# A change to a kernel

A Trainium2 kernel in raw Bass. Each change is traced through the code before it is run; then its result is given, and at the end why.

## The inputs

From the reference program:

~~~python
kernel_name = 'mk_flamingo_gated_d2_seqx_r4_58bd3a'
~~~

The reference program's inputs, by name, type and shape:

~~~text
x: float32 [8, 100, 512]
ctx_2048: float32 [8, 361, 512]
g_xattn: float32 [2]
g_ffn: float32 [2]
L0_xattn_wq: float32 [512, 2048]
L0_xattn_wk: float32 [512, 512]
L0_xattn_wv: float32 [512, 512]
L0_xattn_wo: float32 [2048, 512]
L0_xattn_wk_ctx: float32 [512, 512]
L0_xattn_wv_ctx: float32 [512, 512]
L0_xattn_q_norm_w: float32 [128]
L0_xattn_k_norm_w: float32 [128]
L0_ffn_w_fc: float32 [1280, 512]
L0_ffn_w_proj: float32 [512, 1280]
L1_xattn_Wq: float32 [512, 512]
L1_xattn_bq: float32 [512]
L1_xattn_Wkv: float32 [512, 1024]
L1_xattn_bkv: float32 [1024]
L1_xattn_Wp: float32 [512, 512]
L1_xattn_bp: float32 [512]
L1_ffn_gate_w: float32 [16, 512]
L1_ffn_w1: float32 [16, 512, 352]
L1_ffn_w2: float32 [16, 352, 512]
L1_ffn_sw1: float32 [1, 512, 352]
L1_ffn_sw2: float32 [1, 352, 512]
~~~

## The kernel

This version passes the check below. Parts that the changes do not touch are left out, as marked.

~~~python
from contextlib import ExitStack
# ... lines 2 to 7 stand in the diff
AX = mybir.AxisListType.X
NB, T, D = 8, 100, 512
SC = 361
KC = D // 128
CROWS = (128, 128, 105)
NC = len(CROWS)
COFF = (0, 128, 256)
HQ, HKV, HD = 16, 4, 128
REP = HQ // HKV
KEYS0 = SC + T
ROWS0 = CROWS + (T,)
OFF0 = COFF + (SC,)
EPS_LN, EPS_RMS = 1e-5, 1e-6
NEG = -1e30
FH = 1280
FC = FH // 128
HALF = NB // 2
H1, D1 = 16, 32
KEYS1 = NB * SC
MAGIC = 12582912.0
# ... lines 28 to 36 stand in the diff
                            pattern=[[-1, 128]], channel_multiplier=1).then_inc(done_sem, 1)
def layer0_attention(nc, env, x, ctxT, wq, wk, wv, wo, wkc, wvc, qw, kw, cos, sin, gates):
    X, ident, gate = env["X"], env["ident"], env["gate"]
    with ExitStack() as ctx:
        def sb(name, shape, dt=F32):
            return ctx.enter_context(nc.sbuf_tensor("a_" + name, shape, dt))
        def ps(name, shape, dt=F32):
            return ctx.enter_context(nc.psum_tensor("a_" + name, shape, dt))
        def sem(name):
            return ctx.enter_context(nc.semaphore("a_" + name))
        wq_sb = sb("wq", [128, KC, HQ * HD])
        wk_sb, wv_sb = sb("wk", [128, KC, HKV * HD]), sb("wv", [128, KC, HKV * HD])
        wkc_sb, wvc_sb = sb("wkc", [128, KC, HKV * HD]), sb("wvc", [128, KC, HKV * HD])
        wo_sb = sb("wo", [128, HQ, D])
        ctx_sb = sb("ctx", [128, KC, SC])
        xn, xnT = sb("xn", [T, D]), sb("xnT", [128, KC, T])
        stats, mv = sb("stats", [T, 6]), sb("mv", [T, NB, 2])
        std, rstd = sb("std", [T, NB, 1]), sb("rstd", [T, NB, 1])
        eps_ln, eps_rms = sb("eps_ln", [128, 1]), sb("eps_rms", [128, 1])
        cos_sb, sin_sb = sb("cos", [T, HD]), sb("sin", [T, HD])
        qw_sb, kw_sb = sb("qw", [T, HD]), sb("kw", [128, HD])
        qcos, qsin = sb("qcos", [T, HD]), sb("qsin", [T, HD])
        kcos, ksin = sb("kcos", [T, HD]), sb("ksin", [T, HD])
        sq = sb("sq", [128, 2, 512])
        t1, t2 = sb("t1", [T, 512]), sb("t2", [T, 512])
        qr = sb("qr", [T, HQ * HD])
        kr = sb("kr", [128, 4, HKV * HD])
        qss, kss = sb("qss", [T, HQ]), sb("kss", [128, 4 * HKV])
        qsr, ksr = sb("qsr", [T, HQ]), sb("ksr", [128, 4 * HKV])
        qscale, nqscale = sb("qscale", [T, HQ]), sb("nqscale", [T, HQ])
        kscale = sb("kscale", [128, 4 * HKV])
        qT = sb("qT", [128, HQ, T])
        kT = sb("kT", [128, HKV, KEYS0])
        v_sb = sb("v", [128, 4, HKV * HD])
        identb, mask = sb("identb", [T, T], BF16), sb("mask", [T, T], BF16)
        mx, nm = sb("mx", [T, HQ]), sb("nm", [T, HQ])
        den, rden = sb("den", [T, HQ]), sb("rden", [T, HQ])
# ... lines 74 to 80 left out
        pV, pY = ps("pV", [128, 512]), ps("pY", [128, 512])
        x_in, wkc_in, wq_in, wk_in, wv_in, wvc_in, wo_in, small_in = (
            sem(n) for n in ("x_in", "wkc_in", "wq_in", "wk_in", "wv_in", "wvc_in", "wo_in", "small_in"))
        ctx_in = sem("ctx_in")
        const_ready, mask_ready = sem("const_ready"), sem("mask_ready")
        table_ready = sem("table_ready")
        var_ready, std_ready, xn_ready = sem("var_ready"), sem("std_ready"), sem("xn_ready")
        piece_full = sem("piece_full")
        piece_dve = sem("piece_dve")
        piece_act = sem("piece_act")
        turn_full = sem("turn_full")
        turn_free = sem("turn_free")
        sqrt_done, k_scaled = sem("sqrt_done"), sem("k_scaled")
        s_full, nm_ready = sem("s_full"), sem("nm_ready")
        exp_done = sem("exp_done")
        p_ready = sem("p_ready")
        pv_full = sem("pv_full")
        av_done = sem("av_done")
        y_full, y_done = sem("y_full"), sem("y_done")
        gate_ready = sem("gate_ready")
        PIECES, DVEP, ACTP, TURNS = 13, 9, 12, 24
        XT, Q0, KS, K0, VS, V0 = 0, 1, 5, 6, 9, 10
        SLOT = {0: XT, 1: 1, 3: 2, 5: 3, 7: 4, 9: 5, 11: 6, 13: 7, 15: 8}
        block = ctx.enter_context(nc.Block())
        @block.sync
        def _(sp):
            sp.dma_start(X[0:T], x.rearrange("b p d -> p b d")).then_inc(x_in, 16)
            sp.dma_start(ctx_sb[:], ctxT[0]).then_inc(ctx_in, 16)
            for dst, src in ((cos_sb, cos), (sin_sb, sin), (qw_sb, qw.partition_broadcast(T)),
                             (kw_sb, kw.partition_broadcast(128)), (g_sb, gates.partition_broadcast(128))):
                sp.dma_start(dst[:], src).then_inc(small_in, 16)
            for dst, src, done in ((wq_sb, wq, wq_in), (wk_sb, wk, wk_in), (wkc_sb, wkc, wkc_in),
                                   (wv_sb, wv, wv_in), (wvc_sb, wvc, wvc_in), (wo_sb, wo, wo_in)):
                sp.dma_start(dst[:], src.rearrange("(c p) n -> p c n", p=128)).then_inc(done, 16)
            with sp.Fori(1, NB) as b:
                sp.wait_ge(piece_full, PIECES * b)
# ... lines 117 to 123 stand in the diff
            nc.gpsimd.affine_select(out=mask[:], in_=mask[:], compare_op=ALU.is_ge, fill=NEG, base=0,
                                    pattern=[[-1, T]], channel_multiplier=1)
            nc.gpsimd.affine_select(out=identb[:], in_=identb[:], compare_op=ALU.not_equal, fill=1.0, base=0,
                                    pattern=[[-1, T]], channel_multiplier=1).then_inc(mask_ready, 1)
        @block.tensor
        def _(pe):
            def piece(u, j, first=False):
                if j >= 2:
                    before, w = j - 2, u
                else:
                    before, w = PIECES - 1 - j, None if first else u - 1
                    assert (PIECES - 1) % 2 == 0
                    before = {0: 12, 1: 11}[j]
                if w is not None:
                    if before <= K0 + 2:
                        pe.wait_ge(piece_dve, DVEP * w + before + 1)
                    if before >= 1:
                        pe.wait_ge(piece_act, ACTP * w + before)
                out = pR[j % 2]
                if j == XT:
                    pe.wait_ge(xn_ready, u + 1)
                    for c in range(KC):
                        mm = nc.tensor.transpose(out[:, c * T:(c + 1) * T], xn[:, c * 128:(c + 1) * 128],
                                                 ident[0:T, 0:T])
                    mm.then_inc(piece_full, 1)
                    return
                if j <= KS or j == VS:
                    pe.wait_ge(piece_dve, DVEP * u + XT + 1)
                    n, lhs = T, [xnT[:, c, :] for c in range(KC)]
                else:
                    k = j - (K0 if j < VS else V0)
                    pe.wait_ge(ctx_in, 16 * (u + 1))
                    n, lhs = CROWS[k], [ctx_sb[:, c, COFF[k]:COFF[k] + CROWS[k]] for c in range(KC)]
                if j < KS:
                    pe.wait_ge(wq_in, 16)
                    rhs = [wq_sb[:, c, (j - 1) * 512:j * 512] for c in range(KC)]
                else:
                    w_sb, w_in = ((wk_sb, wk_in) if j == KS else (wkc_sb, wkc_in) if j < VS else
                                  (wv_sb, wv_in) if j == VS else (wvc_sb, wvc_in))
                    pe.wait_ge(w_in, 16)
# ... lines 164 to 167 left out
            def turns_and_values(b):
                pe.wait_ge(piece_dve, DVEP * b + KS)
                for g in range(HKV):
                    pe.wait_ge(turn_free, TURNS * b + g + 1)
                    for r in range(REP):
                        h = REP * g + r
                        mm = nc.tensor.transpose(pT[g % 2][:, r * T:(r + 1) * T], qr[:, h * HD:(h + 1) * HD],
                                                 ident[0:T, 0:T])
# ... lines 176 to 179 left out
                for g in range(HKV):
                    pe.wait_ge(turn_free, TURNS * b + 4 + g + 1)
                    for c in range(4):
                        n = ROWS0[c]
                        mm = nc.tensor.transpose(pT[g % 2][:, OFF0[c]:OFF0[c] + n], kr[0:n, c, g * HD:(g + 1) * HD],
                                                 ident[0:n, 0:n])
# ... lines 186 to 193 left out
            def turn_probs(b, h):
                pe.wait_ge(p_ready, HQ * b + h + 1)
                pe.wait_ge(turn_free, TURNS * b + 8 + h + 1)
                for c in range(4):
                    n = ROWS0[c]
                    mm = nc.tensor.transpose(pT[h % 2][0:n, c * T:(c + 1) * T], P[:, h % 3, OFF0[c]:OFF0[c] + n],
                                             ident[0:T, 0:T])
# ... lines 201 to 219 left out
            def batch(b, more):
                turns_and_values(b)
                for i in range(HQ + 5):
                    if i < HQ:
                        scores(b, i)
                    if more and i in SLOT:
# ... lines 226 to 232 left out
            pe.sem_inc(pv_full, 2)
            pe.wait_ge(const_ready, 1)
# ... lines 235 to 241 left out
        def _(act):
# ... lines 243 to 249 left out
            def batch(b, more):
                for g in range(HKV):
                    act.wait_ge(turn_full, TURNS * b + g + 1)
                    nc.scalar.copy(qT[:, REP * g:REP * (g + 1), :],
# ... lines 254 to 257 left out
                for j in range(VS, VS + 4):
# ... lines 259 to 261 left out
                    nc.scalar.copy(v_sb[0:n, c, :], pR[j % 2][0:n, :]).then_inc(piece_act, 1)
                for g in range(HKV):
                    act.wait_ge(turn_full, TURNS * b + 4 + g + 1)
                    nc.scalar.copy(kT[:, g, :], pT[g % 2][:, 0:KEYS0]).then_inc(turn_free, 1)
                for i in range(HQ + 2):
# ... lines 267 to 270 left out
                    if more and SLOT.get(i, XT) != XT:
                        squares(b + 1, SLOT[i])
                    if i >= 2:
# ... lines 274 to 277 left out
                        nc.scalar.copy(PTs[:, h // REP % 2, :, h % REP * T:(h % REP + 1) * T],
                                       pT[h % 2][:, 0:4 * T].rearrange("p (c t) -> p c t", c=4)).then_inc(turn_free, 1)
            act.sem_inc(turn_free, 2)
            act.sem_inc(exp_done, 2)
# ... lines 282 to 291 left out
        def _(dve):
            def normalise(b):
                nc.vector.tensor_scalar(xn[:], X[0:T, b, :], mv[:, b, 0:1], rstd[:, b, :], ALU.subtract, ALU.mult)\
# ... lines 295 to 329 left out
            def batch(b, more):
# ... lines 331 to 343 left out
                if more:
                    normalise(b + 1)
                dve.drain()
                for i in range(HQ + 5):
# ... lines 348 to 360 left out
                    if more and i in SLOT:
# ... lines 362 to 374 left out
            dve.sem_inc(av_done, 1)
            dve.sem_inc(y_done, 1)
# ... lines 377 to 383 left out
            dve.sem_inc(gate_ready, 1)
# ... lines 385 to 395 left out
            dve.sem_inc(var_ready, 1)
# ... lines 397 to 406 left out
def layer0_ffn(nc, env, w_fcT, w_projT):
    X, ident, gate = env["X"], env["ident"], env["gate"]
    N = HALF * T
    with ExitStack() as ctx:
        def sb(name, shape, dt=F32):
            return ctx.enter_context(nc.sbuf_tensor("b_" + name, shape, dt))
        def ps(name, shape, dt=F32):
            return ctx.enter_context(nc.psum_tensor("b_" + name, shape, dt))
        def sem(name):
            return ctx.enter_context(nc.semaphore("b_" + name))
        wf, wp = sb("wf", [128, KC * FH]), sb("wp", [128, FC * D])
        below = sb("below", [128, KC * FH], BF16)
        qf, qp = sb("qf", [128, KC, FH], BF16), sb("qp", [128, FC, D], BF16)
# ... lines 420 to 424 left out
        xn = sb("xn", [T, 2, D])
        xrest = sb("xrest", [128, 2, KC * T])
        xp = sb("xp", [128, 3, KC, NB * T], BF16)
        relu, hid, rest = sb("relu", [128, 2, N]), sb("hid", [128, 2, N]), sb("rest", [128, 2, N])
        hp = sb("hp", [128, 3, FC, N], BF16)
        pX = [ps(f"pX{i}", [128, 512]) for i in range(2)]
        pH = [ps(f"pH{i}", [128, 512]) for i in range(2)]
        pO = [ps(f"pO{i}", [128, 512]) for i in range(2)]
        pM = ps("pM", [128, 512])
        w_in = [sem("wf_in"), sem("wp_in")]
# ... lines 435 to 446 left out
        def _(sp):
            for i, (dst, src) in enumerate(((wf, w_fcT), (wp, w_projT))):
                sp.dma_start(dst[:].rearrange("p (c n) -> p c n", n=src.shape[1]),
                             src.rearrange("(c p) n -> p c n", p=128)).then_inc(w_in[i], 16)
        @block.tensor
        def _(pe):
            for b in range(NB):
# ... lines 454 to 456 left out
                for c in range(KC):
                    mm = nc.tensor.transpose(pX[b % 2][:, c * T:(c + 1) * T], xn[:, b % 2, c * 128:(c + 1) * 128],
                                             ident[0:T, 0:T])
# ... lines 460 to 465 left out
            with pe.Fori(0, 2) as f:
                for m in range(FC):
                    pe.wait_ge(relu_ready, FC * f + m + 1)
                    k = 0
                    for p in range(3):
                        for c in range(KC):
                            mm = nc.tensor.matmul(pH[m % 2][:, 0:N], qf[:, c, m * 128:(m + 1) * 128],
                                                  xp[:, p, c, bass.ts(f, N)], start=(k == 0), stop=(k == 3 * KC - 1))
# ... lines 474 to 477 left out
                for j in range(HALF):
                    pe.wait_ge(o_done, HALF * f + j + 1)
# ... lines 480 to 487 left out
        def _(act):
            act.sem_inc(relu_ready, 2)
            act.wait_ge(var_ready, 1)
            nc.scalar.activation(std[:], mv[:, :, 1:2], ACT.Sqrt, bias=eps[:]).then_inc(std_ready, 1)
            def high(b):
                act.wait_ge(x_full, b + 1)
                nc.scalar.copy(xp[:, 0, :, b * T:(b + 1) * T], pX[b % 2][:, 0:KC * T].rearrange("p (c t) -> p c t", c=KC))\
                    .then_inc(xhi_ready, 1)
            def middle(b):
                act.wait_ge(xrest_ready, b + 1)
                nc.scalar.copy(xp[:, 1, :, b * T:(b + 1) * T], xrest[:, b % 2, :].rearrange("p (c t) -> p c t", c=KC))\
# ... lines 499 to 504 left out
            for i, w in enumerate((wf, wp)):
                act.wait_ge(w_in[i], 16)
# ... lines 507 to 509 left out
            with act.Fori(0, 2) as f:
                for m in range(FC + 2):
                    if m < FC:
                        act.wait_ge(h_full, FC * f + m + 1)
                        act.wait_ge(sq_ready, FC * f + m + 1)
                        nc.scalar.activation(relu[:, m % 2, :], pH[m % 2][:, 0:N], ACT.Relu).then_inc(relu_ready, 1)
                    if 1 <= m <= FC:
                        act.wait_ge(sq_ready, 2 + FC * f + m)
                        nc.scalar.copy(hp[:, 0, m - 1, :], hid[:, (m - 1) % 2, :]).then_inc(hi_ready, 1)
                    if m >= 2:
                        act.wait_ge(rest_ready, 2 + FC * f + m - 1)
                        nc.scalar.copy(hp[:, 1, m - 2, :], rest[:, (m - 2) % 2, :]).then_inc(mid_ready, 1)
        @block.vector
        def _(dve):
            dve.sem_inc(o_done, 2)
# ... lines 525 to 531 left out
            dve.sem_inc(var_ready, 1)
# ... lines 533 to 535 left out
            def normalise(b):
                if b >= 2:
                    dve.wait_ge(x_full, b - 1)
                nc.vector.tensor_scalar(xn[:, b % 2, :], X[0:T, b, :], mv[:, b, 0:1], rstd[:, b, :],
                                        ALU.subtract, ALU.mult).then_inc(xn_ready, 1)
            def rest_of(b):
                dve.wait_ge(xhi_ready, b + 1)
                nc.vector.tensor_tensor(xrest[:, b % 2, :].rearrange("p (c t) -> p c t", c=KC),
                                        pX[b % 2][:, 0:KC * T].rearrange("p (c t) -> p c t", c=KC),
                                        xp[:, 0, :, b * T:(b + 1) * T], ALU.subtract).then_inc(xrest_ready, 1)
            def low(b):
                dve.wait_ge(xmid_ready, b + 1)
                dve.wait_ge(xrest_ready, b + 1)
                nc.vector.tensor_tensor(xp[:, 2, :, b * T:(b + 1) * T], xrest[:, b % 2, :].rearrange("p (c t) -> p c t", c=KC),
                                        xp[:, 1, :, b * T:(b + 1) * T], ALU.subtract).then_inc(xlo_ready, 1)
# ... lines 551 to 560 left out
            nc.vector.tensor_scalar(mean[:], pM[:, 0:2], 1.0 / (FH * D), 1e-5, ALU.mult, ALU.max)
# ... lines 562 to 569 left out
            for i, (w, q) in enumerate(((wf, qf), (wp, qp))):
                dve.wait_ge(w_in[i], 16)
                nc.vector.tensor_scalar(below[:], w[:], nthr[:, i:i + 1], None, ALU.is_lt)
                dve.drain()
                nc.vector.scalar_tensor_tensor(q[:].rearrange("p c n -> p (c n)"), w[:], thr[:, i:i + 1], below[:],
                                               ALU.is_gt, ALU.subtract).then_inc(q_ready, 1)
                dve.drain()
            dve.sem_inc(sq_ready, 2)
            dve.sem_inc(rest_ready, 2)
            dve.sem_inc(lo_ready, 2)
            with dve.Fori(0, 2) as f:
                for m in range(FC + 2):
# ... lines 582 to 586 left out
                    if 1 <= m <= FC:
# ... lines 588 to 590 left out
                        nc.vector.tensor_tensor(rest[:, (m - 1) % 2, :], hid[:, (m - 1) % 2, :], hp[:, 0, m - 1, :],
                                                ALU.subtract).then_inc(rest_ready, 1)
                    if m >= 2:
                        dve.wait_ge(mid_ready, FC * f + m - 1)
                        dve.wait_ge(rest_ready, 2 + FC * f + m - 1)
                        nc.vector.tensor_tensor(hp[:, 2, m - 2, :], rest[:, (m - 2) % 2, :], hp[:, 1, m - 2, :],
                                                ALU.subtract).then_inc(lo_ready, 1)
                for j in range(HALF):
                    dve.wait_ge(o_full, HALF * f + j + 1)
                    nc.vector.scalar_tensor_tensor(X[0:T, HALF * f + j, :], pO[j % 2][0:T, :], scale[0:T, :],
                                                   X[0:T, HALF * f + j, :], ALU.mult, ALU.add).then_inc(o_done, 1)
# ... lines 602 to 609 left out
def layer1_context(nc, env, ctxT, Wkv, bkv):
# ... lines 611 to 613 left out
    with ExitStack() as ctx:
        def sb(name, shape, dt=F32):
            return ctx.enter_context(nc.sbuf_tensor("c_" + name, shape, dt))
        def ps(name, shape, dt=F32):
            return ctx.enter_context(nc.psum_tensor("c_" + name, shape, dt))
        def sem(name):
            return ctx.enter_context(nc.semaphore("c_" + name))
# ... lines 621 to 624 left out
        Vf = sb("Vf", [128, NCH, D])
        bias = sb("bias", [128, 2 * D])
        kb, kq, rest = sb("kb", [128, D]), sb("kq", [128, D]), sb("rest", [128, D])
        absv = sb("absv", [128, D])
        amax, step, inv = sb("amax", [128, H1]), sb("step", [128, H1]), sb("inv", [128, H1])
        k3 = sb("k3", [128, 2, H1, 3 * D1], BF16)
        vmax, vall, vinv = sb("vmax", [128, D]), sb("vall", [128, D]), sb("vinv", [128, D])
# ... lines 632 to 636 left out
        w_in, bias_in, ident_ready = sem("w_in"), sem("bias_in"), sem("ident_ready")
# ... lines 638 to 643 left out
        turned = sem("turned")
# ... lines 645 to 650 left out
        def _(sp):
            sp.dma_start(ctx_sb[0], ctxT[0]).then_inc(ctx_in[0], 16)
            sp.dma_start(wkv, Wkv.rearrange("(c p) n -> p c n", p=128)).then_inc(w_in, 16)
# ... lines 654 to 668 left out
        def _(pe):
            def turn(w, k):
# ... lines 671 to 678 left out
                mm.then_inc(turned, 1)
            pe.sem_inc(turned, 2)
            pe.wait_ge(w_in, 16)
            pe.wait_ge(ident_ready, 1)
            with pe.Fori(0, NB // 2) as w:
                for k in range(BODY):
# ... lines 685 to 689 left out
                    for half, out in ((0, pK[k % 2]), (1, pV[k % 2])):
                        for d in range(KC):
                            mm = nc.tensor.matmul(out[0:n, :], ctx_sb[i][:, d, COFF[c]:COFF[c] + n],
                                                  wkv[:, d, half * D:(half + 1) * D], start=(d == 0), stop=(d == KC - 1))
# ... lines 694 to 698 left out
        def _(act):
            act.sem_inc(copied, 4)
            act.wait_ge(var_ready, 1)
            nc.scalar.activation(std[:], mv[:, :, 1:2], ACT.Sqrt, bias=eps[:]).then_inc(std_ready, 1)
            with act.Fori(0, NB // 2) as w:
                for k in range(BODY + 1):
                    if k < BODY:
                        n = CROWS[k % NC]
                        act.wait_ge(kq_ready, BODY * w + k + 1)
                        act.wait_ge(turned, BODY * w + k + 1)
                        nc.scalar.copy(k3[0:n, k % 2, :, 0:D1], kq[0:n, :].rearrange("p (h d) -> p h d", d=D1))\
# ... lines 710 to 714 left out
                        nc.scalar.copy(k3[0:n, k % 2, :, D1:2 * D1], rest[0:n, :].rearrange("p (h d) -> p h d", d=D1))\
                            .then_inc(mid_ready, 1)
                    if k >= 1:
                        q = k - 1
                        n = CROWS[q % NC]
                        act.wait_ge(turned, 2 + BODY * w + q + 1)
                        at = 2 * SC * w + SC * (q // NC) + COFF[q % NC]
                        for j in range(2):
                            nc.scalar.copy(K3T[:, 8 * j:8 * j + 8, bass.ds(at, n)],
# ... lines 724 to 726 left out
        def _(dve):
            dve.sem_inc(kv_read, 2)
            dve.sem_inc(lo_ready, 1)
# ... lines 730 to 738 left out
            dve.sem_inc(var_ready, 1)
            dve.wait_ge(std_ready, 1)
            nc.vector.reciprocal(rstd[:], std[:])
            with dve.Fori(0, NB // 2) as w:
                for k in range(BODY):
# ... lines 744 to 748 left out
                    nc.vector.tensor_tensor(kb[0:n, :], pK[k % 2][0:n, :], bias[0:n, 0:D], ALU.add)
# ... lines 750 to 759 left out
                    nc.vector.tensor_tensor(Vf[0:n, ch, :], pV[k % 2][0:n, :], bias[0:n, D:2 * D], ALU.add)\
# ... lines 761 to 763 left out
                    nc.vector.tensor_tensor(heads(rest), heads(kq), k3[0:n, k % 2, :, 0:D1], ALU.subtract)\
# ... lines 765 to 769 left out
                    nc.vector.tensor_tensor(k3[0:n, k % 2, :, 2 * D1:3 * D1], heads(rest), k3[0:n, k % 2, :, D1:2 * D1],
                                            ALU.subtract).then_inc(lo_ready, 1)
            dve.drain()
            dve.sem_inc(vmax_ready, 1)
# ... lines 774 to 782 left out
def layer1_attention(nc, env, Wq, bq, Wp, bp):
    X, gate, ident, identb, mv, rstd = (env[k] for k in ("X", "gate", "ident", "identb", "mv", "rstd"))
# ... lines 785 to 793 left out
    with ExitStack() as ctx:
        def sb(name, shape, dt=F32):
            return ctx.enter_context(nc.sbuf_tensor("d_" + name, shape, dt))
        def ps(name, shape, dt=F32):
            return ctx.enter_context(nc.psum_tensor("d_" + name, shape, dt))
        def sem(name):
            return ctx.enter_context(nc.semaphore("d_" + name))
        wq, wp = sb("wq", [128, KC, D]), sb("wp", [128, KC, D])
        bq_sb, bp_sb = sb("bq", [T, D]), sb("bp", [T, D])
        xn, xnT = sb("xn", [T, D]), sb("xnT", [128, KC, T])
        qb = sb("qb", [T, D])
# ... lines 805 to 815 left out
        O, On, OT, y = sb("O", [T, D]), sb("On", [T, D]), sb("OT", [128, KC, T]), sb("y", [T, D])
        pS = [ps(f"pS{s}", [128, 1024]) for s in range(PARTS)]
        pT = [ps(f"pT{i}", [128, 512]) for i in range(2)]
        w_in, bias_in = sem("w_in"), sem("bias_in")
# ... lines 820 to 835 left out
        def extra(i, first, more):
            return (None if first else OUT.get(i)) or (NEXT.get(i) if more else None)
        def order(first, more):
            out = []
            for i in range(LAG, H1 + LAG):
                out += [("t", i - LAG, g) for g in range(PARTS)] + [("v", i - LAG)]
                if extra(i, first, more):
                    out.append(extra(i, first, more))
            return out if more else out + LAST
        def places(names):
            return {name: (n % 2, n // 2) for n, name in enumerate(names)}
        START, PER0, PER = len(FIRST) // 2, len(order(True, True)) // 2, len(order(False, True)) // 2
        assert len(FIRST) % 2 == 0 and len(order(True, True)) % 2 == 0 and len(order(False, True)) % 2 == 0
        def uses(t, first, more):
            return places(order(first, more)), START if first else START + PER0 + PER * (t - 1)
# ... lines 851 to 855 left out
        def _(sp):
            sp.dma_start(wq[:], Wq.rearrange("(c p) n -> p c n", p=128)).then_inc(w_in, 16)
            sp.dma_start(bq_sb[:], bq.partition_broadcast(T)).then_inc(bias_in, 16)
            sp.dma_start(bp_sb[:], bp.partition_broadcast(T)).then_inc(bias_in, 16)
            sp.dma_start(wp[:], Wp.rearrange("(c p) n -> p c n", p=128)).then_inc(w_in, 16)
        @block.tensor
        def _(pe):
# ... lines 863 to 866 left out
            def turn_x(at, base, t):
                bank = take(at, base, "x")
                pe.wait_ge(xn_ready, t + 1)
                for c in range(KC):
                    mm = nc.tensor.transpose(pT[bank][:, c * T:(c + 1) * T], xn[:, c * 128:(c + 1) * 128], ident[0:T, 0:T])
# ... lines 872 to 891 left out
            def turn_O(at, base, t, name="o"):
                pe.wait_ge(O_ready, t + 1)
                bank = take(at, base, name)
                for c in range(KC):
                    mm = nc.tensor.transpose(pT[bank][:, c * T:(c + 1) * T], On[:, c * 128:(c + 1) * 128], ident[0:T, 0:T])
# ... lines 897 to 936 left out
            def tile(t, first, more):
                at, base = uses(t, first, more)
                for i in range(LAG, H1 + LAG):
                    new = (t, i) if i < H1 else (t + 1, i - H1)
                    slot(at, base, t, i - LAG, new if i < H1 or more else None)
                    use = extra(i, first, more)
# ... lines 943 to 952 left out
                if not more:
# ... lines 954 to 956 left out
            pe.wait_ge(w_in, 32)
# ... lines 958 to 971 left out
        def _(act):
            def copy_x(at, base, t):
                bank = full(act, at, base, "x")
                nc.scalar.copy(xnT[:], pT[bank][:, 0:KC * T].rearrange("p (c t) -> p c t", c=KC)).then_inc(t_free[bank], 1)
                act.drain()
                act.sem_inc(xnT_ready, 1)
            def copy_q(at, base, t, j):
                bank = full(act, at, base, ("q3a", "q3b")[j])
                nc.scalar.copy(Q3T[:, 8 * j:8 * j + 8, :],
# ... lines 981 to 983 left out
                act.sem_inc(q_ready, 1)
            def copy_O(at, base, name="o"):
                bank = full(act, at, base, name)
                nc.scalar.copy(OT[:], pT[bank][:, 0:KC * T].rearrange("p (c t) -> p c t", c=KC)).then_inc(t_free[bank], 1)
                act.drain()
                act.sem_inc(OT_ready, 1)
            def exps(t, h, between=None):
                act.wait_ge(nm_ready, H1 * t + h + 1)
                act.wait_ge(rounded, H1 * t + h + 1)
                for s, (key, keys) in enumerate(PIECE):
# ... lines 994 to 998 left out
            def copy_probs(at, base, t, h):
                for g in range(3):
                    bank = full(act, at, base, ("t", h, g))
                    nc.scalar.copy(IT[:, h % 2, G * g:G * (g + 1), :].rearrange("p r t -> p (r t)").bitcast(F32),
                                   pT[bank][:, 0:G * T // 2]).then_inc(t_free[bank], 1)
            def outputs(at, base, t, h, first=True):
# ... lines 1005 to 1007 left out
                nc.scalar.copy(O[:, h * D1:(h + 1) * D1], pT[bank][0:T, 0:D1]).then_inc(t_free[bank], 1)
            def tile(t, first, more):
                at, base = uses(t, first, more)
                for i in range(LAG, H1 + LAG):
                    copy_probs(at, base, t, i - LAG)
                    if i < H1 or more:
# ... lines 1014 to 1017 left out
                    use = extra(i, first, more)
# ... lines 1019 to 1025 left out
                act.sem_inc(o_done, 1)
                if not more:
                    copy_O(at, base, "last_o")
            for s in range(PARTS):
                act.sem_inc(e_done[s], 1)
            for i in range(2):
                act.sem_inc(t_free[i], 1)
# ... lines 1033 to 1043 left out
        def _(dve):
            heads = lambda t_: t_[:].rearrange("p (h d) -> p h d", d=D1)
            def normalise(t):
                nc.vector.tensor_scalar(xn[:], X[0:T, t, :], mv[:, t, 0:1], rstd[:, t, :], ALU.subtract, ALU.mult)\
# ... lines 1048 to 1066 left out
            def maxima(t, h):
                first = PARTS * (h % 2)
                for s, (_, keys) in enumerate(PIECE):
# ... lines 1070 to 1096 left out
            def tile(t, first, more):
                at, base = uses(t, first, more)
                for i in range(LAG, H1 + LAG):
                    if i == H1:
                        nc.vector.tensor_copy(dsum[:, 0:H1 - 1, :], den[:, 0:H1 - 1, :])
                        if more:
# ... lines 1103 to 1105 left out
                    elif more:
# ... lines 1107 to 1111 left out
                    elif more:
# ... lines 1113 to 1115 left out
                    if i == LAG and more:
                        normalise(t + 1)
                    use = extra(i, first, more)
# ... lines 1119 to 1124 left out
                if not more:
                    dve.drain()
                    finish(t)
                    for part in range(3):
                        add_O(at, base, t, part, "last_y")
                dve.drain()
            dve.sem_inc(rounded, 2)
            for i in range(2):
                nc.vector.memset(I[:, i, KEYS1:KEYS1 + PAD], 0.0)
            dve.wait_ge(bias_in, 32)
            dve.drain()
            normalise(0)
            at = places(FIRST)
            for part in range(3):
                take_q(at, 0, part)
            quantise_q()
            dve.drain()
            steps(0)
            maxima(0, 0)
            maxima(0, 1)
            rounds(0, 0)
            tile(0, True, True)
            with dve.Fori(1, NB - 1) as t:
                tile(t, False, True)
            tile(NB - 1, False, False)
def layer1_moe(nc, env, gate_wT, w1, w2):
    X, gate, ident = env["X"], env["gate"], env["ident"]
    N = HALF * T
    GR, GS = 4, 4
    with ExitStack() as ctx:
        def sb(name, shape, dt=F32):
            return ctx.enter_context(nc.sbuf_tensor("e_" + name, shape, dt))
        def ps(name, shape, dt=F32):
            return ctx.enter_context(nc.psum_tensor("e_" + name, shape, dt))
        def sem(name):
            return ctx.enter_context(nc.semaphore("e_" + name))
        NW = 2
        w1_sb = [sb(f"w1{i}", [128, KC, EH]) for i in range(NW)]
# ... lines 1163 to 1170 stand in the diff
        pair = sb("pair", [T, NB * GR, 6])
        gscore = sb("gscore", [T, NB, GR])
        grank, gcmp = sb("grank", [T, NB, GR]), sb("gcmp", [T, NB, GR])
        rank, cmp = sb("rank", [T, NB, NE]), sb("cmp", [T, NB, NE])
        total = sb("total", [T, NB, 1])
        weight = sb("weight", [T, NB, NE + 1])
        pH = [ps(f"pH{i}", [128, 512]) for i in range(3)]
        pO = [ps(f"pO{i}", [128, 512]) for i in range(4)]
        pX = pO[0:2]
        w_in = [sem(f"w_in{i}") for i in range(NW)]
        gw_in = sem("gw_in")
        var_ready, std_ready = sem("var_ready"), sem("std_ready")
        xn_ready, x_full, xT_ready = sem("xn_s"), sem("x_full"), sem("xT_s")
# ... lines 1184 to 1189 stand in the diff
        block = ctx.enter_context(nc.Block())
        NM = len(EROWS)
        HPER, OPER = 2 * NM, NB
        def number(e, i):
            return e if isinstance(e, int) else NW * e + i
        @block.sync
        def _(sp):
            def load(e, i):
                sp.dma_start(w1_sb[i][:], w1[e]).then_inc(w_in[i], 16)
                sp.dma_start(w2_sb[i][:, 0:2, :], w2[e, 0:256, :].rearrange("(c p) n -> p c n", p=128)).then_inc(w_in[i], 16)
                sp.dma_start(w2_sb[i][0:EROWS[2], 2, :], w2[e, 256:EH, :]).then_inc(w_in[i], 16)
            sp.dma_start(gw[:], gate_wT.rearrange("(c p) n -> p c n", p=128)).then_inc(gw_in, 16)
            for i in range(NW):
                load(i, i)
            with sp.Fori(1, NE // NW) as w:
                for i in range(NW):
                    sp.wait_ge(w_used[i], w)
                    load(NW * w + i, i)
            sp.wait_ge(w_used[0], NE // NW)
            load(NE, 0)
        @block.tensor
        def _(pe):
            pe.sem_inc(o_full, OPER)
            for b in range(NB):
                pe.wait_ge(xn_ready, b + 1)
                if b >= 2:
                    pe.wait_ge(xT_ready, b - 1)
                for c in range(KC):
                    mm = nc.tensor.transpose(pX[b % 2][:, c * T:(c + 1) * T], xn[:, b % 2, c * 128:(c + 1) * 128],
                                             ident[0:T, 0:T])
                mm.then_inc(x_full, 1)
            pe.wait_ge(gw_in, 16)
            pe.wait_ge(xT_ready, NB)
            for b in range(NB):
                for c in range(KC):
# ... lines 1225 to 1255 stand in the diff
            expert(NE, 0)
        @block.scalar
        def _(act):
            act.sem_inc(h_ready, 3)
            act.wait_ge(var_ready, 1)
# ... lines 1261 to 1283 stand in the diff
            def op(ins):
                dve.drain()
            nc.vector.memset(eps[:], EPS_LN)
            for b in range(NB):
                nc.vector.bn_stats(stats[:], X[0:T, b, :])
                dve.drain()
                nc.vector.bn_aggr(mv[:, b, :], stats[:])
                dve.drain()
            dve.sem_inc(var_ready, 1)
            dve.wait_ge(std_ready, 1)
            nc.vector.reciprocal(rstd[:], std[:])
            dve.drain()
            for b in range(NB):
                if b >= 2:
# ... lines 1298 to 1303 stand in the diff
            op(nc.vector.tensor_tensor(pair[:, :, 3:5], s4[:, :, 0:2], s4[:, :, 2:4], ALU.add))
            op(nc.vector.tensor_tensor(pair[:, :, 5:6], s4[:, :, 0:1], s4[:, :, 3:4], ALU.add))
            op(nc.vector.tensor_reduce(gscore[:].rearrange("p b g -> p (b g)"), pair[:], AX, ALU.max))
            def rank_of(rank_, cmp_, v, n):
                op(nc.vector.memset(rank_[:], 0.0))
                for j in range(n):
                    if j + 1 < n:
                        nc.vector.tensor_tensor(cmp_[:, :, j + 1:n], v[:, :, j:j + 1].to_broadcast([T, NB, n - j - 1]),
                                                v[:, :, j + 1:n], ALU.is_ge)
                    if j:
                        nc.vector.tensor_tensor(cmp_[:, :, 0:j], v[:, :, j:j + 1].to_broadcast([T, NB, j]),
                                                v[:, :, 0:j], ALU.is_gt)
                    op(nc.vector.memset(cmp_[:, :, j:j + 1], 0.0))
                    op(nc.vector.tensor_tensor(rank_[:], rank_[:], cmp_[:], ALU.add))
            rank_of(grank, gcmp, gscore, GR)
            op(nc.vector.tensor_scalar(grank[:], grank[:], 2.0, None, ALU.is_lt))
            op(nc.vector.tensor_tensor(s4, s4, grank[:].rearrange("p b g -> p (b g)").unsqueeze(2)
                                       .to_broadcast([T, NB * GR, GS]), ALU.mult))
            rank_of(rank, cmp, score, NE)
            op(nc.vector.tensor_scalar(rank[:], rank[:], 2.0, None, ALU.is_lt))
            op(nc.vector.tensor_tensor(score[:], score[:], rank[:], ALU.mult))
            op(nc.vector.tensor_reduce(total[:], score[:], AX, ALU.add))
            op(nc.vector.tensor_scalar(total[:], total[:], 1e-20, None, ALU.add))
            op(nc.vector.reciprocal(total[:], total[:]))
            op(nc.vector.memset(weight[:], 1.0))
# ... lines 1329 to 1346 stand in the diff
        ident = ctx.enter_context(nc.sbuf_tensor("ident", [128, 128], F32))
        gate = ctx.enter_context(nc.sbuf_tensor("gate", [128, 4], F32))
        env = {"X": X, "ident": ident, "gate": gate}
        layer0_attention(nc, env, dram["x"], dram["ctxT"], dram["wq"], dram["wk"], dram["wv"], dram["wo"],
                         dram["wk_ctx"], dram["wv_ctx"], dram["q_norm_w"], dram["k_norm_w"], dram["cos"], dram["sin"],
                         dram["gates"])
        layer0_ffn(nc, env, dram["w_fcT"], dram["w_projT"])
        with ExitStack() as inner:
            def sb(name, shape, dt=F32):
                env[name] = inner.enter_context(nc.sbuf_tensor(name, shape, dt))
            sb("mv", [T, NB, 2])
            sb("rstd", [T, NB, 1])
            sb("identb", [128, 128], BF16)
            sb("vstep", [128, D])
            sb("K3T", [96, H1, KEYS1], BF16)
            sb("scratch", [128, KC * (1024 + 2 * SC)])
            env["V"] = env["scratch"][:, 0:NB * NC * D // 2].bitcast(BF16).rearrange("p (c n) -> p c n", n=D)
            layer1_context(nc, env, dram["ctxT"], dram["Wkv"], dram["bkv"])
            layer1_attention(nc, env, dram["Wq"], dram["bq"], dram["Wp"], dram["bp"])
        layer1_moe(nc, env, dram["gate_wT"], dram["w1"], dram["w2"])
        store_out(nc, env, out)
def store_out(nc, env, out):
    X = env["X"]
    with ExitStack() as ctx:
        stored = ctx.enter_context(nc.semaphore("stored"))
        block = ctx.enter_context(nc.Block())
        @block.sync
        def _(sp):
            sp.dma_start(out.rearrange("b p d -> p b d"), X[0:T]).then_inc(stored, 16)
            sp.wait_ge(stored, 16)
def rope_tables():
    import numpy as np
    inv = (1.0 / np.float32(10000.0) ** (np.arange(0, HD, 2, dtype=np.float32) / np.float32(HD))).astype(np.float32)
    f = np.outer(np.arange(T, dtype=np.float32), inv).astype(np.float32)
    cos, sin = np.cos(f).astype(np.float32), np.sin(f).astype(np.float32)
    return np.concatenate([cos, cos], 1), np.concatenate([-sin, sin], 1)
def kernel(**inputs):
# ... lines 1384 to 1389 left out
    data = {
# ... lines 1391 to 1401 left out
        "w1": _np.concatenate([a["L1_ffn_w1"], a["L1_ffn_sw1"]]).reshape(NE + 1, KC, 128, EH).transpose(0, 2, 1, 3),
# ... lines 1403 to 1411 left out
    out = nc.dram_tensor("out_0", (NB, T, D), F32, kind="ExternalOutput").ap()
# ... lines 1413 to 1415 left out
~~~

## The check

Each version is built for the chip and then run in the instruction-level simulator with its race detector on. The run must end, and the outputs must be finite and agree with the reference within bounds. A version can fail by a data race, a semaphore race, a deadlock, NaN or inf, wrong values, a read of memory that it has not written, or a refusal by the build. The simulator fills memory that was never written with NaN and refuses most reads of bytes that still belong to an earlier tile. The race detector takes semaphore waits and drains, with what follows from them, as order. Queue order serves between TensorE's matmuls and transposes, except in the row-tile case below; on another engine it does not order a compute instruction's write after an earlier compute instruction's read, whatever the distance. It also counts as data races, when nothing orders them, two engines on one PSUM bank and 32-partition quadrant, reads included; two matmuls from different row tiles of one tiling mode into one bank and quadrant; and two Pool instructions in which different Q7 cores both read or both write the same 16 partitions, the cores being counted from each operand's start partition. A wait on an engine's compute instruction covers its earlier compute instructions. Most reads of SBUF or PSUM bytes last written under another tensor's name are refused, padding included.

## Change 1, to the kernel above

~~~diff
--- before.py
+++ after.py
@@ -2,6 +2,7 @@
 import concourse.bass as bass
 from concourse import mybir
 F32 = mybir.dt.float32
+F32R = mybir.dt.float32r
 BF16 = mybir.dt.bfloat16
 ALU = mybir.AluOpType
 ACT = mybir.ActivationFunctionType
@@ -28,9 +29,7 @@
 NE, EH = 16, 352
 EROWS = (128, 128, 96)
 assert sum(CROWS) == SC and sum(EROWS) == EH
-def rows(ap, n):
-    return ap[0:n]
-def make_identity(pool, nc, tile, zero_sem, done_sem):
+def make_identity(pool, nc, tile, done_sem):
     nc.gpsimd.memset(tile[:], 0.0)
     pool.drain()
     nc.gpsimd.affine_select(out=tile[:], in_=tile[:], compare_op=ALU.not_equal, fill=1.0, base=0,
@@ -117,7 +116,7 @@
                 sp.dma_start(ctx_sb[:], ctxT[b]).then_inc(ctx_in, 16)
         @block.gpsimd
         def _(pool):
-            make_identity(pool, nc, ident, None, const_ready)
+            make_identity(pool, nc, ident, const_ready)
             nc.gpsimd.memset(mask[:], 0.0)
             nc.gpsimd.memset(identb[:], 0.0)
             pool.drain()
@@ -1163,8 +1162,12 @@
         w2_sb = [sb(f"w2{i}", [128, len(EROWS), D]) for i in range(NW)]
         gw = sb("gw", [128, KC, NE])
         xn = sb("xn", [T, 2, D])
+        w1_hl = [sb(f"w1_hl{i}", [128, 2, KC, EH], F32R) for i in range(NW)]
+        w2_hl = [sb(f"w2_hl{i}", [128, 2, len(EROWS), D], F32R) for i in range(NW)]
         xT = sb("xT", [128, KC, NB * T])
+        xT_hl = sb("xT_hl", [128, 2, KC, NB * T], F32R)
         hT = sb("hT", [128, 2, len(EROWS), N])
+        hT_hl = sb("hT_hl", [128, 2, 2, len(EROWS), N], F32R)
         stats, mv, eps = sb("stats", [T, 6]), sb("mv", [T, NB, 2]), sb("eps", [T, 1])
         std, rstd = sb("std", [T, NB, 1]), sb("rstd", [T, NB, 1])
         score = sb("score", [T, NB, NE])
@@ -1184,6 +1187,10 @@
         logits_full, score_ready = sem("logits_full"), sem("score_s")
         h_full = sem("h_full")
         h_ready = sem("h_ready")
+        h_split = sem("h_split")
+        xT_split = sem("xT_split")
+        w1_hi, w2_hi = sem("w1_hi"), sem("w2_hi")
+        w1_split, w2_split = sem("w1_split"), sem("w2_split")
         o_full = sem("o_full")
         o_done = sem("o_done")
         w_used = [sem(f"w_used{i}") for i in range(NW)]
@@ -1225,31 +1232,35 @@
                     mm = nc.tensor.matmul(pX[0][0:T, b * NE:(b + 1) * NE], xT[:, c, b * T:(b + 1) * T], gw[:, c, :],
                                           start=(c == 0), stop=(c == KC - 1))
             mm.then_inc(logits_full, 1)
+            PASSES = ((0, 0), (0, 1), (1, 0))
             def hidden_half(e, i, half):
                 if half == 0:
-                    pe.wait_ge(w_in[i], 48 * (e // NW + 1) if isinstance(e, int) else 48 * (e + 1))
+                    pe.wait_ge(w1_split, number(e, i) + 1)
                 for m in range(NM):
                     k = NM * half + m
                     pe.wait_ge(h_ready, HPER * number(e, i) + k + 1)
-                    for c in range(KC):
-                        mm = nc.tensor.matmul(pH[m][0:EROWS[m], 0:N], w1_sb[i][:, c, m * 128:m * 128 + EROWS[m]],
-                                              xT[:, c, half * N:(half + 1) * N], start=(c == 0), stop=(c == KC - 1))
+                    for n, (c, (w_, x_)) in enumerate((c, p) for c in range(KC) for p in PASSES):
+                        mm = nc.tensor.matmul(pH[m][0:EROWS[m], 0:N], w1_hl[i][:, w_, c, m * 128:m * 128 + EROWS[m]],
+                                              xT_hl[:, x_, c, half * N:(half + 1) * N], start=(n == 0), stop=(n == 3 * KC - 1))
                     mm.then_inc(h_full, 1)
             def output_half(e, i, half):
-                pe.wait_ge(h_ready, 3 + HPER * number(e, i) + NM * (half + 1))
+                pe.wait_ge(h_split, 6 + HPER * number(e, i) + NM * (half + 1))
+                if half == 0:
+                    pe.wait_ge(w2_split, number(e, i) + 1)
                 for j in range(HALF):
                     k = HALF * half + j
                     pe.wait_ge(o_done, OPER * number(e, i) + k + 1)
                     bank = pO[k % 4]
-                    for m in range(NM):
-                        mm = nc.tensor.matmul(bank[0:T, :], hT[0:EROWS[m], half, m, j * T:(j + 1) * T],
-                                              w2_sb[i][0:EROWS[m], m, :], start=(m == 0), stop=(m == NM - 1))
+                    for n, (m, (h_, w_)) in enumerate((m, p) for m in range(NM) for p in PASSES):
+                        mm = nc.tensor.matmul(bank[0:T, :], hT_hl[0:EROWS[m], h_, half, m, j * T:(j + 1) * T],
+                                              w2_hl[i][0:EROWS[m], w_, m, :], start=(n == 0), stop=(n == 3 * NM - 1))
                     mm.then_inc(o_full, 1)
             def expert(e, i):
                 hidden_half(e, i, 0)
                 hidden_half(e, i, 1)
                 output_half(e, i, 0)
                 output_half(e, i, 1)
+            pe.wait_ge(xT_split, NB)
             with pe.Fori(0, NE // NW) as w:
                 for i in range(NW):
                     expert(w, i)
@@ -1261,23 +1272,35 @@
             nc.scalar.activation(std[:], mv[:, :, 1:2], ACT.Sqrt, bias=eps[:]).then_inc(std_ready, 1)
             for b in range(NB):
                 act.wait_ge(x_full, b + 1)
-                nc.scalar.copy(xT[:, :, b * T:(b + 1) * T], pX[b % 2][:, 0:KC * T].rearrange("p (c t) -> p c t", c=KC))\
-                    .then_inc(xT_ready, 1)
+                turned = pX[b % 2][:, 0:KC * T].rearrange("p (c t) -> p c t", c=KC)
+                nc.scalar.copy(xT[:, :, b * T:(b + 1) * T], turned)
+                nc.scalar.copy(xT_hl[:, 0, :, b * T:(b + 1) * T], turned).then_inc(xT_ready, 1)
             act.wait_ge(logits_full, 1)
             nc.scalar.activation(score[:], pX[0][0:T, 0:NB * NE].rearrange("p (b e) -> p b e", e=NE), ACT.Sigmoid)\
                 .then_inc(score_ready, 1)
-            def expert(e, i):
+            def weights_hi(e, i):
+                act.wait_ge(w_in[i], 48 * (e // NW + 1) if isinstance(e, int) else 48 * (e + 1))
+                nc.scalar.copy(w1_hl[i][:, 0], w1_sb[i][:]).then_inc(w1_hi, 1)
+                nc.scalar.copy(w2_hl[i][:, 0, 0:2, :], w2_sb[i][:, 0:2, :])
+                nc.scalar.copy(w2_hl[i][0:EROWS[2], 0, 2, :], w2_sb[i][0:EROWS[2], 2, :]).then_inc(w2_hi, 1)
+            def expert(e, i, after=None):
                 at = number(e, i)
                 for half in range(2):
                     for m in range(NM):
                         act.wait_ge(h_full, HPER * at + NM * half + m + 1)
+                        act.wait_ge(h_split, HPER * at + NM * half + m + 1)
                         if m == 0:
                             act.wait_ge(o_full, OPER * at + HALF * half + HALF)
-                        nc.scalar.activation(hT[0:EROWS[m], half, m, :], pH[m][0:EROWS[m], 0:N], ACT.Silu)\
+                        n = EROWS[m]
+                        nc.scalar.activation(hT[0:n, half, m, :], pH[m][0:n, 0:N], ACT.Silu)
+                        nc.scalar.activation(hT_hl[0:n, 0, half, m, :], pH[m][0:n, 0:N], ACT.Silu)\
                             .then_inc(h_ready, 1)
+                if after:
+                    weights_hi(*after)
+            weights_hi(0, 0)
             with act.Fori(0, NE // NW) as w:
                 for i in range(NW):
-                    expert(w, i)
+                    expert(w, i, (w + i, 1 - i))
             expert(NE, 0)
         @block.vector
         def _(dve):
@@ -1298,6 +1321,11 @@
                     dve.wait_ge(x_full, b - 1)
                 nc.vector.tensor_scalar(xn[:, b % 2, :], X[0:T, b, :], mv[:, b, 0:1], rstd[:, b, :],
                                         ALU.subtract, ALU.mult).then_inc(xn_ready, 1)
+            for b in range(NB):
+                dve.wait_ge(xT_ready, b + 1)
+                cols = slice(b * T, (b + 1) * T)
+                nc.vector.tensor_tensor(xT_hl[:, 1, :, cols], xT[:, :, cols], xT_hl[:, 0, :, cols], ALU.subtract)\
+                    .then_inc(xT_split, 1)
             dve.wait_ge(score_ready, 1)
             s4 = score[:].rearrange("p b (g k) -> p (b g) k", k=GS)
             op(nc.vector.tensor_tensor(pair[:, :, 0:3], s4[:, :, 0:3], s4[:, :, 1:4], ALU.add))
@@ -1329,18 +1357,41 @@
             op(nc.vector.tensor_tensor(weight[:, :, 0:NE], score[:], total[:].to_broadcast([T, NB, NE]), ALU.mult))
             op(nc.vector.tensor_scalar(weight[:], weight[:], gate[0:T, 3:4], None, ALU.mult))
             dve.sem_inc(o_done, 4)
-            def expert(e, i):
+            dve.sem_inc(h_split, 6)
+            def split_w1(at, i):
+                dve.wait_ge(w1_hi, at + 1)
+                nc.vector.tensor_tensor(w1_hl[i][:, 1], w1_sb[i][:], w1_hl[i][:, 0], ALU.subtract).then_inc(w1_split, 1)
+            def split_w2(at, i):
+                dve.wait_ge(w2_hi, at + 1)
+                nc.vector.tensor_tensor(w2_hl[i][:, 1, 0:2, :], w2_sb[i][:, 0:2, :], w2_hl[i][:, 0, 0:2, :], ALU.subtract)
+                n = EROWS[2]
+                nc.vector.tensor_tensor(w2_hl[i][0:n, 1, 2, :], w2_sb[i][0:n, 2, :], w2_hl[i][0:n, 0, 2, :], ALU.subtract)\
+                    .then_inc(w2_split, 1)
+                dve.drain()
+                dve.sem_inc(w_used[i], 1)
+            def expert(e, i, more=True):
                 at = number(e, i)
+                for half in range(2):
+                    for m in range(NM):
+                        dve.wait_ge(h_ready, 3 + HPER * at + NM * half + m + 1)
+                        n = EROWS[m]
+                        nc.vector.tensor_tensor(hT_hl[0:n, 1, half, m, :], hT[0:n, half, m, :],
+                                                hT_hl[0:n, 0, half, m, :], ALU.subtract).then_inc(h_split, 1)
+                if more:
+                    split_w1(at + 1, 1 - i)
                 for k in range(NB):
+                    if more and k == HALF:
+                        split_w2(at + 1, 1 - i)
                     dve.wait_ge(o_full, OPER + OPER * at + k + 1)
                     nc.vector.scalar_tensor_tensor(X[0:T, k, :], pO[k % 4][0:T, :], weight[:, k, bass.ds(at, 1)],
                                                    X[0:T, k, :], ALU.mult, ALU.add).then_inc(o_done, 1)
                 dve.drain()
-                dve.sem_inc(w_used[i], 1)
+            split_w1(0, 0)
+            split_w2(0, 0)
             with dve.Fori(0, NE // NW) as w:
                 for i in range(NW):
                     expert(w, i)
-            expert(NE, 0)
+            expert(NE, 0, more=False)
 def build(nc, dram, out, stop="E"):
     with ExitStack() as ctx:
         X = ctx.enter_context(nc.sbuf_tensor("X", [128, NB, D], F32))
~~~

### Trace

1. The diff, hunk by hunk.
   - Header: adds `F32R`.
   - Helpers: drops `rows` and the unused `zero_sem` parameter of `make_identity`; the printed caller follows.
   - MoE buffers: adds `w1_hl`, `w2_hl` (two each), `xT_hl` and `hT_hl`, all F32R with a hi/lo index.
   - Semaphores: adds `h_split`, `xT_split`, `w1_hi`, `w2_hi`, `w1_split`, `w2_split`.
   - PE: hidden matmuls run 12 passes and output matmuls 9, reading only the `_hl` buffers, with waits on the split semaphores.
   - ScalarE: a second copy of each turned x, `weights_hi`, and a second Silu into `hT_hl`.
   - VectorE: subtracts for the lo parts; `w_used` moves from the end of an expert to `split_w2`.

2. Helpers. `make_identity(pool, nc, ident, const_ready)` matches the new signature. Lines 654 to 668 are left out; whether another caller stands there cannot be read, so nothing rests on it.

3. Space, per partition. X, ident and gate take 16,912 bytes; w1 11,264; w2 12,288; gw 256; xn 4,096; w1_hl 22,528; w2_hl 24,576; xT 12,800; xT_hl 25,600; hT 9,600; hT_hl 19,200. The sum is 159,120 bytes, and the small router tiles add a few KiB. The Trainium skill gives about 208 KiB usable, so the buffers fit with room left.

4. Operand legality. Both matmul operands are F32R, and every F32R byte is written by a ScalarE copy or Silu, or by a VectorE subtract, with F32R output. Moving widths are 400 and 512, each within one 2 KiB bank. Output starts at partition 0. All VectorE pairs of SBUF inputs start at partition 0, so the cross-quadrant hang does not arise. The Trainium skill does not state what precision float32r keeps.

5. Are all read rows written? `w2_hl` chunk 2 is read at `0:EROWS[m]` = 0:96, and both hi and lo are written at `0:EROWS[2]` = 0:96. `hT_hl` uses the same n on both sides. `w1_hl` and `xT_hl` are written on all 128 partitions. No unwritten byte is read.

6. x split. ScalarE writes `xT` without an increment, then `xT_hl[:, 0]` with `xT_ready`. A wait on the second covers the first, so VectorE's `wait_ge(xT_ready, b + 1)` covers both inputs, and PE's reuse of pX covers both bank reads. PE waits `xT_split, NB` before the first hidden matmul; VectorE gives 8. Does the new loop block the router? It waits only on ScalarE copies, whose transposes need `xn_ready` increments issued earlier. It runs through.

7. Weight values on ScalarE. `weights_hi(0, 0)` waits `w_in[0]` at 48. In the loop, i = 0 passes (w, 1), which waits `w_in[1]` at 48(w+1) for expert 2w+1. With i = 1 it passes (w+1, 0), waiting 48(w+2) for expert 2w+2. At w = 7 this is 432, that is nine loads: the initial one, seven from `Fori(1, 8)`, and `load(NE, 0)`. The count meets exactly.

8. Raw weight reuse. The old increment followed PE's use; now raw w1 and w2 are read only by ScalarE and VectorE. `split_w2` waits `w2_hi`, the last ScalarE read, and `split_w1` of the same expert is earlier on VectorE. Then `dve.drain()` precedes `sem_inc(w_used[i], 1)`. Buffer 0 is incremented for experts 0, 2, …, 14, eight times before the last load's wait of 8; expert 16 makes it nine. Buffer 1 gets 1, 3, …, so `w_used[1] >= w` is met. A load cannot overrun a reader.

9. Can `weights_hi` for expert at+1 overwrite `w1_hl[1-i]` or `w2_hl[1-i]` while PE still reads them for at-1? ScalarE runs it after waiting `h_full` for all six groups of expert at. PE issues those after `output_half` of at-1, and matmuls complete in program order per the Trainium skill. The `h_full` wait therefore covers those reads. VectorE's lo write waits `w1_hi` or `w2_hi`, and so inherits this order.

10. hT reuse. ScalarE waits `h_split` at 6at+3half+m+1 with a head start of 6. For at = 0 the head start suffices. For at = 1, j = 0 needs 7, which is the split of expert 0, group 0. That VectorE read of `hT` and `hT_hl[0]` is thus done. PE's reads of `hT_hl` are covered by `o_full` at 8at+4half+4; with the head start of 8 this is expert at-1's outputs of that half. At at = 16, half 1 needs 136 = 8 + 128, all outputs of expert 15. The waits are neither loose nor excessive.

11. VectorE's lo write of `hT_hl` waits `h_ready` at 3+6at+3half+m+1, which is the second Silu and covers the first. That Silu came after the `o_full` wait, so PE's old lo reads are ordered too. Is pH freed early? `h_ready` sits on the second Silu, so both reads finish before PE writes the bank three groups later. Same-engine rewrites on VectorE are separated by the drain closing each expert.

12. Output. PE waits `h_split` at 6+6at+3(half+1): for at = 0, values 9 and 12, reached after 3 and 6 subtracts. `w2_split` needs at+1. pO reuse keeps `o_done` with its head start of 4.

13. Is there a cycle? VectorE in expert at does six h splits, then `split_w1(at+1)`, which needs ScalarE to finish the twelve Silus of at and the load of at+1. That load needs `w_used` from `split_w2(at-1)`, done in VectorE's expert at-2. ScalarE's half 1 needs outputs of at-1, and VectorE finished accumulating those before expert at. PE's hidden at+1 waits `w1_split` of at+2, and comes after its own outputs of at; outputs k = 0..3 need only earlier `o_done`. At k = 4 `split_w2` needs `w2_hi`, independent of PE's outputs. For at = 0, `split_w1(0, 0)` needs only the first load. In the last expert `more=False` skips the splits, and ScalarE has `after=None`. Each edge points backwards.

14. Semaphore races. Each new semaphore has one incrementing engine, counts only upwards, and is waited at an exact ordinal. `h_split`'s 6 come from VectorE ahead of its first subtract increments. `w_used` comes from VectorE alone.

15. Values. `PASSES` takes hi·hi, hi·lo and lo·hi; the index order (w_, x_) matches hidden, and (h_, w_) matches output. `start` is at n = 0 and `stop` at 3·KC−1 or 3·NM−1, so each accumulation is closed. The router still uses plain fp32 `xT`, so expert choice is unaltered. Only lo·lo is lost, which is small if a write to F32R rounds.

16. Weighing. No fault was found in the printed lines. The riskiest new access is `weights_hi` overwriting weights that PE used one expert before; `act.wait_ge(h_full, HPER * at + NM * half + m + 1)` orders it. What remains open is float32r rounding and the unseen `make_identity` callers. The forecast is a pass.

Verdict before the run: it passes the check (chance of passing: 88 in 100).

### Result

The version passed the check.

## Why change 1 passed

A near version deadlocked:

~~~text
DeadlockException: Deadlock detected!
simulate(): machine quiescent with 30 timeline(s) still parked — deadlock:
  core 0 I-10066: parked on SemWait { wait: SyncWait { sync_type: semaphore, id: 96, ant_name: Some("barrier_Pool_Activation_PE_DVE_SP_gather"), wait_mode: sem_ge_imm, wait_value: Some(4), wait_reg: None }, receive_overhead_ns: 8 }
  core 0 I-10193: parked on SemWait { wait: SyncWait { sync_type: semaphore, id: 217, ant_name: Some("e_w_used1"), wait_mode: sem_ge_reg, wait_value: None, wait_reg: Some("SP_SP___fori_8681_i_snap_8684") }, receive_overhead_ns: 0 }
[cut]
~~~

From that version to this one:

~~~diff
--- before.py
+++ after.py
@@ -1358,4 +1358,5 @@
             op(nc.vector.tensor_scalar(weight[:], weight[:], gate[0:T, 3:4], None, ALU.mult))
             dve.sem_inc(o_done, 4)
+            dve.sem_inc(h_split, 6)
             def split_w1(at, i):
                 dve.wait_ge(w1_hi, at + 1)
~~~

The place that could most easily have stalled is the new two-way handshake between ScalarE and VectorE. Before its first Silu, ScalarE waits for `h_split` at `HPER * at + NM * half + m + 1`, which is 1 at expert 0. VectorE's first counted split follows `dve.wait_ge(h_ready, 3 + HPER * at + NM * half + m + 1)`, that is 4, and only 3 comes free; the fourth is posted by the second Silu (into `hT_hl`), which stands behind that same wait. `dve.sem_inc(h_split, 6)` breaks the circle. Six is one expert's groups, the number of `hT` slots, so expert 1's first wait, 7, asks for expert 0's first split.

The near version lacks only that line. ScalarE waits for 1 and VectorE for 4, so neither moves. SP then passes `w_used[0]`, posted by `split_w2(0, 0)`, and loads buffer 0. It next waits for `w_used[1]`, which only `split_w2` in expert 0 could post, after the blocked splits. This is the printed wait on `e_w_used1`; the cut message does not print the `h_split` wait, so that link is traced from the code. PE's output wait of 9 would lack the same 6. The deciding rule comes from the code: a wait needs an increment that does not depend on it.

On a chip. No chip run of this version is shown, and a pass in the simulator leaves that open.

The trace in hindsight. The forecast was right. Step 10 decided it ("For at = 0 the head start suffices"), with step 14 placing the 6 before the subtract increments. Step 16 ranked the weight overwrite as riskiest; the near run shows the head start mattered.

Step 4, "every F32R byte is written", is false: partitions 96 to 127 of chunk 2 in `w2_hl` and `hT_hl` are not written, though none is read.

Step 13, "need only earlier `o_done`": outputs also wait on `h_split` and, at half 0, `w2_split`. "independent of PE's outputs": `w2_hi` follows ScalarE's `o_full` waits on the previous expert's outputs. "needs only the first load": `split_w1(0, 0)` also needs `w1_hi`. All these edges still point backwards.

The pass settles the unseen callers and shows that the float32r precision is within the check's bounds, in the simulator; it does not by itself show that a write to F32R rounds.

To carry over. When a change adds a wait in both directions between two engines over reused slots, run the first trip by hand and check that one side's first waits are skipped, or that it gets a head start of no more than the slots available, which the other side posts before its own first wait in the circle.
